# A change to a kernel

A Trainium2 kernel in raw Bass. Each change is traced through the code before it is run; then its result is given, and at the end why.

## The inputs

From the reference program:

~~~python
kernel_name = 'mk_gps_d1_gnn_r8_47cd07'
~~~

The reference program's inputs, by name, type and shape:

~~~text
x: float32 [6250, 256]
src: int32 [106250]
dst: int32 [106250]
edge_attr_256: float32 [106250, 256]
L0_gnn_weights: float32 [512, 256]
L0_gnn_h_bias: float32 [256]
L0_mix_w_qkv: float32 [256, 768]
L0_mix_b_qkv: float32 [768]
L0_mix_kln_g: float32 [32]
L0_mix_kln_b: float32 [32]
L0_mix_vln_g: float32 [32]
L0_mix_vln_b: float32 [32]
L0_mix_w1: float32 [256, 256]
L0_mix_b1: float32 [256]
L0_mix_w2: float32 [256, 256]
L0_mix_b2: float32 [256]
L0_ffn_Wr: float32 [256, 8]
L0_ffn_br: float32 [8]
L0_ffn_W1: float32 [8, 256, 512]
L0_ffn_b1: float32 [8, 512]
L0_ffn_W2: float32 [8, 512, 256]
L0_ffn_b2: float32 [8, 256]
L0_ffn_gamma: float32 [256]
L0_ffn_beta: float32 [256]
~~~

## The kernel

This version passes the check below. Parts that the changes do not touch are left out, as marked.

~~~python
from contextlib import ExitStack
import concourse.bass as bass
from concourse import mybir
ALU = mybir.AluOpType
ACT = mybir.ActivationFunctionType
AX = mybir.AxisListType.X
F32 = mybir.dt.float32
F32R = mybir.dt.float32r
F16 = mybir.dt.float16
I32 = mybir.dt.int32
U32 = mybir.dt.uint32
ds = bass.ds
P = 128
N = 6250
D = 256
E = 106250
KC = D // P
TN = 125
NT = N // TN
CN = 2 * TN
NC = NT // 2
CW = 256
GT = 10
HT = GT // 2
GE = P * GT
NG = -(-E // GE)
LAST = E - GE
W = 128
PASSES = -(-N // W)
NPAD = PASSES * W + W
HEADS = 8
HC = D // HEADS
GR = 2 * HEADS
EX = 8
F = 512
FC = 2 * F // P
EPS = 1e-5
CAPACITY = float(-(-N * 5 // (4 * EX)))
BLK = 10
GAP = 12000
MASKED = 1.0e6
def fin(it, back=0):
    return it + 3 - back
def wait_past(eng, semaphore, value):
    if not (isinstance(value, int) and value <= 0):
        eng.wait_ge(semaphore, value)
def gps_layer(nc, x, src_l, dst_l, edges, wgnn, hbias, w_qkv, wq_t, b_qkv, bq_l, kln_g, kln_b, vln_g, vln_b,
              w1, b1_l, w2, b2, wr, br, fw1, fb1_l, fw2, fb2, gamma, beta, out):
    ctx = ExitStack()
    with ctx:
        def alloc(stack):
            return lambda name, shape, dt=F32: stack.enter_context(nc.sbuf_tensor(name, shape, dt))
        def sem(name):
            return ctx.enter_context(nc.semaphore(name))
        table = nc.dram_tensor("xn_table", [N, 2 * D], F16, kind="Internal").ap()
        base_d = nc.dram_tensor("base_rows", [CN + N, D], F32, kind="Internal").ap()
        deg_d = nc.dram_tensor("deg_row", [1, N], F32, kind="Internal").ap()
# ... lines 58 to 82 left out
        src_sb = sbe("src_sb", [P, NG * GT], I32)
        idx = sbe("idx", [P, 2 * GT], I32)
        gmin = sbe("gmin", [P, NG])
        bcol = sbe("bcol", [NG, 1])
# ... lines 87 to 138 left out
        rst = sbn("rst", [TN, 2, 2])
# ... lines 140 to 184 left out
        bank = [ctx.enter_context(nc.psum_tensor(f"bank{b}", [P, 512], F32)) for b in range(8)]
# ... lines 186 to 188 left out
        zero_blk = acc_y[:, :, :].rearrange("p c n -> p (c n)").rearrange("p (b n) -> p b n", b=NT // BLK)
        dst_i = e32[:, :, :].rearrange("p k d -> p (k d)")[:, 0:NG * GT].bitcast(I32)
        rel_tmp = e32[:, :, :].rearrange("p k d -> p (k d)")[:, NG * GT:2 * NG * GT]
        rel_g = rel[:, :].rearrange("p (g k) -> p g k", k=GT)
        slots = [range(0, HT), range(HT, GT)]
        def wide(ap, n, m):
            return ap.unsqueeze(2).broadcast_to([ap.shape[0], n, m])
        s_dst, s_src, s_wkv, s_par, s_w2 = (sem(f"s_{n}") for n in ("dst", "src", "wkv", "par", "w2"))
        s_x = [sem(f"s_x{b}") for b in range(NT // BLK)]
        s_st, s_mv, s_ps, s_r1, s_xn, s_hi16, s_lo16, s_zero = (sem(f"s_{n}") for n in (
# ... lines 199 to 203 left out
        s_gat = [[sem(f"s_gat{u}{h}") for h in range(2)] for u in range(2)]
        s_idx, s_carry, s_fl, s_flx, s_tp, s_flt, s_pj, s_acc, s_dacc = (sem(f"s_{n}") for n in (
            "idx", "carry", "fl", "flx", "tp", "flt", "pj", "acc", "dacc"))
        s_hot, s_ehi, s_hot16, s_elo, s_edge, s_seg = ([sem(f"s_{n}{h}") for h in range(2)] for n in (
            "hot", "ehi", "hot16", "elo", "edge", "seg"))
# ... lines 209 to 216 left out
        s_pass, s_sums, s_pz, s_br, s_carry_v = (sem(f"s_{n}") for n in ("pass", "sums", "pz", "br", "carry_v"))
        s_dg, s_rw, s_hc, s_np, s_na, s_nd, s_y, s_fs, s_fv, s_sdn, s_rst, s_r2, s_mean = (
            sem(f"s_{n}") for n in ("dg", "rw", "hc", "np", "na", "nd", "y", "fs", "fv", "sdn", "rst", "r2", "mean"))
        s_bl, s_ft, s_fx = ([sem(f"s_{n}{u}") for u in range(2)] for n in ("bl", "ft", "fx"))
        s_rd, s_rp, s_ra, s_rm, s_top = (sem(f"s_{n}") for n in ("rd", "rp", "ra", "rm", "top"))
# ... lines 222 to 229 left out
        PAIRS_KV, PAIRS_MIX, PAIRS_REST = NT // 2, NC // 2, (NG - NT - 2 * (NC // 2) - 4) // 2
        G_MIX = NT + 2
        G_ODD = G_MIX + 2 * PAIRS_MIX
        G_REST = G_ODD + 2
        def schedule(eng, body, between, last=None):
            with eng.Fori(0, PAIRS_KV) as i:
                for u in range(2):
                    body(i * 2 + u, u, i, kv=i * 2 + u)
            between(0)
            for u in range(2):
                body(NT + u, u, NT // 2)
                between(1 + u)
            with eng.Fori(0, PAIRS_MIX) as i:
                for u in range(2):
                    body(i * 2 + (G_MIX + u), u, i + G_MIX // 2, mix=i * 2 + u)
            body(G_ODD, 0, G_ODD // 2, mix=NC - 1)
            body(G_ODD + 1, 1, G_ODD // 2, put=NC - 1)
            with eng.Fori(0, PAIRS_REST - 1) as i:
                for u in range(2):
                    body(i * 2 + (G_REST + u), u, i + G_REST // 2)
            for u in range(2):
                (last or body)(NG - 2 + u, u, NG // 2 - 1, ahead=u == 0)
        def general(eng, body, start=None, epilogue=None, last=None):
            eng.wait_ge(s_rel, 1)
            ok = eng.value_load(ok_i[0:1, 0:1], min_val=0, max_val=1)
            with eng.If(ok < 1):
                with eng.Fori(1, PASSES) as k:
                    if start is not None:
                        start(k)
                    with eng.Fori(0, NG // 2 - 1) as i:
                        for u in range(2):
                            body(k * NG + (i * 2 + u), u, k * (NG // 2) + i, g=i * 2 + u)
                    for u in range(2):
                        (last or body)(k * NG + (NG - 2 + u), u, k * (NG // 2) + (NG // 2 - 1), g=NG - 2 + u, ahead=u == 0)
                if epilogue is not None:
                    epilogue(NG * PASSES)
            if epilogue is not None:
                with eng.Else():
                    epilogue(NG)
        def chunks(eng, step):
            for c in range(2):
                step(c, c, 0)
            with eng.Fori(1, NC // 2 - 1) as i:
                for u in range(2):
                    step(i * 2 + u, u, i)
            for c in range(NC - 3, NC):
                step(c, c % 2, c // 2)
        @block.sync
        def _(sp):
            sp.dma_start(e32[:, :, :].rearrange("p k d -> p (k d)")[:, 0:NG * GT].bitcast(I32), dst_l).then_inc(s_dst, 16)
            for b in range(NT // BLK):
                rows = x[b * BLK * TN:(b + 1) * BLK * TN, :].rearrange("(t p) d -> p t d", p=TN)
                for a, z in ((0, 112), (112, TN)):
                    sp.dma_start(x_all[a:z, b * BLK:(b + 1) * BLK, :], rows[a:z]).then_inc(s_x[b], 16)
            sp.dma_start(src_sb[:, :], src_l).then_inc(s_src, 16)
            for c in range(KC):
                for j in range(2):
# ... lines 287 to 302 left out
            for b in range(NT // BLK):
                sp.wait_ge(s_lo16, b + 1)
                rows = table[b * BLK * TN:(b + 1) * BLK * TN, :].rearrange("(t p) d -> p t d", p=TN)
                o = (b % 2) * BLK
                for a, z in ((0, 112), (112, TN)):
                    sp.dma_start(rows[a:z], gring[a:z, o:o + BLK, :]).then_inc(s_tab[b % 2], 16)
            sp.wait_ge(s_wsplit, 2)
            sp.dma_start(w2_sb, w2.rearrange("(c p) d -> p c d", p=P)).then_inc(s_w2, 16)
            sp.wait_ge(s_rel, 1)
            def load_group(it, u, pair, start, kv, mix):
                rows = edges[ds(start, GE), :].rearrange("(p k) d -> p k d", k=GT)
                if kv is not None:
                    xr = x[ds(kv * TN, TN), :]
                if mix is not None:
                    xr = x[ds(mix * CN, CN), :].rearrange("(t p) d -> p t d", p=TN)
                for h in range(2):
                    part = rows[:, h * HT:(h + 1) * HT, :]
                    sp.wait_ge(s_elo[h], fin(it, 1))
                    sp.dma_start(e32[:, h * HT:(h + 1) * HT, :], part).then_inc(s_e[u][h], 16)
# ... lines 322 to 327 left out
            def body(it, u, pair, kv=None, mix=None, g=None, ahead=True, put=None):
                load_group(it, u, pair, (it if g is None else g) * GE, kv, mix)
            def last(it, u, pair, g=None, ahead=True):
                load_group(it, u, pair, (NG - 2) * GE if u == 0 else LAST, None, None)
            def between(step):
                if step == 2:
                    sp.wait_ge(s_xst, NT + 2)
            schedule(sp, body, between, last)
# ... lines 336 to 342 left out
            def fetch(c, u, i):
                rows = base_d[ds(c * CN + CN, CN), :].rearrange("(t p) d -> p t d", p=TN)
                wait_past(sp, s_bl[u], i * 32)
                for a, z in ((0, 112), (112, TN)):
                    sp.dma_start(x2[a:z, ds(c * 2, 2), :], rows[a:z]).then_inc(s_bl[u], 16)
            fetch(0, 0, 0)
            fetch(1, 1, 0)
            with sp.Fori(1, NC // 2) as i:
                for u in range(2):
                    fetch(i * 2 + u, u, i)
# ... lines 353 to 367 left out
            def store(c, u, i):
                rows = out[ds(c * CN, CN), :].rearrange("(t p) d -> p t d", p=TN)
                sp.wait_ge(s_res[u], i + 1)
                sp.dma_start(rows, res[:, u, :, :]).then_inc(s_out[u], 16)
            with sp.Fori(0, NC // 2) as i:
                for u in range(2):
                    store(i * 2 + u, u, i)
# ... lines 375 to 378 left out
        def _(pool):
# ... lines 380 to 398 left out
            def small(b):
                pool.wait_ge(s_mv, BLK * (b + 1))
                pool.tensor_scalar(ve[:, :], mvs[:, :, 1], EPS, None, ALU.add).then_inc(s_ps, 1)
                if b:
                    pool.wait_ge(s_r1, b)
                pool.tensor_scalar(nm[:, :], mvs[:, :, 0], -1.0, None, ALU.mult).then_inc(s_ps, 1)
                pool.wait_ge(s_ps, 3 * b + 2)
                pool.tensor_tensor(r1[:, ds(b * BLK, BLK)], ve[:, :], half[:, :], ALU.pow).then_inc(s_ps, 1)
                pool.wait_ge(s_ps, 3 * b + 3)
                pool.tensor_tensor(nmr1[:, ds(b * BLK, BLK)], nm[:, :], r1[:, ds(b * BLK, BLK)],
                                   ALU.mult).then_inc(s_r1, 1)
            def zero(b):
                pool.wait_ge(s_lo16, b + 1)
                pool.memset(zero_blk[:, ds(b, 1), :] if not isinstance(b, int) else zero_blk[:, b:b + 1, :],
                            0.0).then_inc(s_zero, 1)
            pool.wait_ge(s_const, 10)
# ... lines 415 to 421 left out
            def body(it, u, pair, kv=None, mix=None, g=None, ahead=True, put=None):
                pool.wait_ge(s_idx, fin(it))
                pool.sem_inc(s_carry, 1)
                for k in range(u * GT, (u + 1) * GT):
                    pool.indirect_dma_start(
                        out=gring[:, k, :], out_offset=None, in_=table,
                        in_offset=bass.IndirectOffsetOnAxis(ap=idx[:, k:k + 1], axis=0),
                    ).then_inc(s_gat[u][k % GT // HT], 16)
            with pool.Fori(0, NG // 2) as i:
                for u in range(2):
                    body(i * 2 + u, u, i)
            general(pool, body)
            pool.sem_inc(s_r2, 4)
            pool.wait_ge(s_sums, 1)
            def scales(c, u, i):
                pool.wait_ge(s_rst, c + 1)
                pool.tensor_copy(r2[:, ds(c * 2, 2)], rst[:, u, :]).then_inc(s_r2, 1)
                pool.tensor_tensor(nmr2[:, ds(c * 2, 2)], nmn[:, u, :], rst[:, u, :], ALU.mult).then_inc(s_r2, 1)
            scales(0, 0, 0)
            with pool.Fori(0, NC // 2) as i:
                for u in range(2):
                    scales(i * 2 + (1 + u), 1 - u, i)
            pool.wait_ge(s_top, 1)
            pool.memset(halfx[:, :], -0.5).then_inc(s_hc, 1)
            pool.wait_ge(s_hc, 1)
            pool.wait_ge(s_b2w, 1)
            pool.wait_ge(s_fb, 16 * 6)
            def residual(c, u, i):
                pool.wait_ge(s_xl2[u], i * 2 + 2)
                wait_past(pool, s_od[u], i)
                pool.tensor_tensor(xlb[:, u, :, :], xl[:, u, :, :], b2w[:, :].unsqueeze(1).broadcast_to([TN, 2, D]),
                                   ALU.add).then_inc(s_xlb[u], 1)
            def step(c, u, i):
                if not (isinstance(c, int) and c + 1 >= NC):
                    residual(c + 1, 1 - u, i + u)
                wait_past(pool, s_res[u], i)
                pool.tensor_tensor(xb[:, u, :, :], x2[:, ds(c * 2, 2), :], berow[:, :].unsqueeze(1).broadcast_to([TN, 2, D]),
                                   ALU.add).then_inc(s_xb[u], 1)
                pool.wait_ge(s_vx, c * 2 + 2)
                wait_past(pool, s_bnx, c)
                pool.tensor_tensor(rx[:, u, :], vex[:, u, :], halfx[:, :], ALU.pow).then_inc(s_rx, 1)
                pool.wait_ge(s_rx, c + 1)
                pool.tensor_tensor(bnx[:, u, :], nmx[:, u, :], rx[:, u, :], ALU.mult).then_inc(s_bnx, 1)
            residual(0, 0, 0)
            chunks(pool, step)
        @block.scalar
        def _(act):
            def copy(o, i):
                return nc.scalar.activation(o, i, ACT.Copy)
# ... lines 471 to 498 left out
            def flush(it, u):
                act.wait_ge(s_seg[1], fin(it, 1))
                act.wait_ge(s_tp, fin(it, 2))
                act.wait_ge(s_pj, fin(it, 2))
                copy(fl[:, :], ps_seg[1 - u][:, D:2 * D]).then_inc(s_fl, 1)
                copy(fl_t[:, 0:KC, :], ps_seg[1 - u][:, 0:D].rearrange("p (c n) -> p c n", c=KC)).then_inc(s_flx, 1)
            def flush_t(it):
                act.wait_ge(s_tp, fin(it, 1))
                copy(fl_t[:, KC:, :], ps_t[:, 0:D].rearrange("p (c n) -> p c n", c=KC)).then_inc(s_flt, 1)
            def epilogue(it):
                flush(it, 0)
                flush_t(it)
            def prepare(it, u, pair, h):
                act.wait_ge(s_e[u][h], 16 * (pair + 1))
                act.wait_ge(s_edge[h], fin(it, 1))
                copy(e_hi[:, h * HT:(h + 1) * HT, :], e32[:, h * HT:(h + 1) * HT, :]).then_inc(s_ehi[h], 1)
            def prepare16(it, h):
                act.wait_ge(s_hot[h], fin(it))
                act.wait_ge(s_seg[h], fin(it, 1))
                act.wait_ge(s_edge[1], fin(it, 1))
                copy(s16[:, h * HT:(h + 1) * HT, :], s32[:, h * HT:(h + 1) * HT, :].bitcast(F32)).then_inc(s_hot16[h], 1)
            def first_half(it, pair):
                prepare(it, 0, pair, 0)
                prepare16(it, 0)
            def body(it, u, pair, kv=None, mix=None, g=None, ahead=True, put=None):
# ... lines 524 to 569 left out
                if ahead:
                    prepare16(it + 1, 0)
            def between(step):
                if step == 2:
                    nc.scalar.activation(tab_in[:, 2:3], tab_in[:, 0:1], ACT.Gelu)
                    act.wait_ge(s_c, 3)
                    copy(m_hi[:, :, :], p_sb[:, :, :]).then_inc(s_ca, 1)
            first_half(0, 0)
            schedule(act, body, between)
            general(act, body, lambda k: first_half(k * NG, k * (NG // 2)), epilogue)
            act.wait_ge(s_sums, 1)
            act.wait_ge(s_nd, 2)
            nc.scalar.activation(degs[:, 1, :], degs[:, 0, :], ACT.Sqrt).then_inc(s_na, 1)
            def stage(c, u, i):
                act.wait_ge(s_ft[u], i + 1)
                copy(y_st[:, u, :, :], acc_y[:, :, ds(c * CN, CN)]).then_inc(s_y, 1)
            def deviation(c, u):
                act.wait_ge(s_fv, c * 2 + 1)
                nc.scalar.activation(sdn[:, u, :], ven[:, u, :], ACT.Sqrt).then_inc(s_sdn, 1)
            stage(0, 0, 0)
            with act.Fori(0, NC // 2) as i:
                for u in range(2):
                    stage(i * 2 + (1 + u), 1 - u, i + u)
                    deviation(i * 2 + u, u)
            deviation(NC - 1, 0)
            act.wait_ge(s_rd, 5)
            nc.scalar.activation(rt[0:1, 2, :], rt[0:1, 1, :], ACT.Exp, bias=rs[0:1, 1:2]).then_inc(s_ra, 1)
            act.wait_ge(s_rd, 16)
            nc.scalar.activation(rt[0:1, 9, :], rt[0:1, 8, :], ACT.Exp, bias=rs[0:1, 5:6]).then_inc(s_ra, 1)
            act.wait_ge(s_rd, 21)
            nc.scalar.activation(rt[0:1, 12, 0:2], rt[0:1, 11, 0:2], ACT.Exp, bias=rs[0:1, 8:9]).then_inc(s_ra, 1)
            for j in range(2):
                act.wait_ge(s_fw1[j], 16)
                copy(fw1_hi[:, :, j * F:(j + 1) * F], fw1_st[:, j, :, :]).then_inc(s_w1h, 1)
            for j in range(2):
                act.wait_ge(s_w2s, j + 1)
                copy(fw2_hi[:, j * (FC // 2):(j + 1) * (FC // 2), :], fw2_st[:, j, :, :]).then_inc(s_w2h, 1)
            act.wait_ge(s_fb, 16 * 6)
            def rows(c, u, i):
                wait_past(act, s_xlb[u], i)
                wait_past(act, s_xtp[u], i)
                for j in range(2):
                    nc.scalar.activation(xl[:, u, j, :], x2[:, ds(c * 2 + j, 1), :], ACT.Identity, bias=nmr2[:, ds(c * 2 + j, 1)],
                                         scale=r2[:, ds(c * 2 + j, 1)]).then_inc(s_xl2[u], 1)
            def rows_hi(c, u, i):
                act.wait_ge(s_xtp[u], i + 1)
                copy(xf_hi[:, :, 0:CN], ps_xt[:, 0:KC * CN].rearrange("p (c n) -> p c n", c=KC)).then_inc(s_xfh, 1)
            def hidden(c, u, i):
                for q in range(FC // 2):
                    act.wait_ge(s_g1, c * (FC // 2) + (q + 1))
                    if not (isinstance(c, int) and c == 0):
                        act.wait_ge(s_hl, c * (FC // 2) + (q + 1 - FC // 2))
                    for f in range(2 * q, 2 * q + 2):
                        nc.scalar.activation(h32[:, f, :], bank[q][:, (f % 2) * CW:(f % 2 + 1) * CW], ACT.Gelu,
                                             bias=fb1c[:, f:f + 1]).then_inc(s_ge, 1)
                    act.wait_ge(s_ge, c * FC + (2 * q + 2))
                    wait_past(act, s_g2[u], i)
                    copy(h_hi[:, u, 2 * q:2 * q + 2, :], h32[:, 2 * q:2 * q + 2, :]).then_inc(s_hh, 1)
            def normed(c, u, i):
                act.wait_ge(s_bnx, c + 1)
                wait_past(act, s_out[u], i * 16)
                for j in range(2):
                    nc.scalar.activation(res[:, u, j, :], o_sb[:, u, j, :], ACT.Identity, bias=bnx[:, u, j:j + 1],
                                         scale=rx[:, u, j:j + 1]).then_inc(s_rn[u], 1)
            def step(c, u, i):
                fixed = isinstance(c, int)
                if not (fixed and c + 2 >= NC):
                    rows(c + 2, u, i + 1)
                if not (fixed and c + 1 >= NC):
                    hidden(c + 1, 1 - u, i + u)
                if not (fixed and c + 2 >= NC):
                    rows_hi(c + 2, u, i + 1)
                if not (fixed and c == 0):
                    normed(c - 1, 1 - u, i + (u - 1))
            rows(0, 0, 0)
            rows_hi(0, 0, 0)
            rows(1, 1, 0)
            hidden(0, 0, 0)
            rows_hi(1, 1, 0)
            chunks(act, step)
            normed(NC - 1, (NC - 1) % 2, NC // 2)
        @block.tensor
        def _(pe):
# ... lines 653 to 674 left out
            def products(hi, lo):
                return ((hi[0], hi[1]), (hi[0], lo[1]), (lo[0], hi[1]))
            def transposes(it):
                pe.wait_ge(s_fl, fin(it, 1))
                pe.wait_ge(s_flt, fin(it, 2))
                for c in range(KC):
                    mm = pe.transpose(ps_t[:, c * W:(c + 1) * W], fl[:, c * P:(c + 1) * P], ident[:, :])
                mm.then_inc(s_tp, 1)
            def project(it):
                pe.wait_ge(s_flx, fin(it, 1))
                pe.wait_ge(s_flt, fin(it, 1))
                pe.wait_ge(s_acc, fin(it, 2))
                for o in range(KC):
                    for c in range(4):
                        mm = pe.matmul(ps_y[:, o * W:(o + 1) * W], lhsT=wg[:, c, o * P:(o + 1) * P], rhs=fl_t[:, c, :],
                                       start=c == 0, stop=c == 3)
                mm.then_inc(s_pj, 1)
            def epilogue(it):
                transposes(it)
                project(it)
            def edge_part(it, u, h):
                pe.wait_ge(s_hot[h], fin(it))
                pe.wait_ge(s_ehi[h], fin(it))
                if h == 1:
                    pe.wait_ge(s_hot16[0], fin(it))
                    pe.wait_ge(s_hot16[1], fin(it))
                    pe.wait_ge(s_dacc, fin(it, 1))
                    for k in range(GT):
                        pe.matmul(ps_deg[0:1, 0:W], lhsT=ones16[:, :], rhs=s16[:, k, :], start=k == 0, stop=k == GT - 1)
                if h == 0:
                    pe.wait_ge(s_flx, fin(it, 2))
# ... lines 706 to 708 left out
                for k in slots[h]:
                    mm = pe.matmul(ps_seg[u][:, D:2 * D], lhsT=s32[:, k, :], rhs=e_lo[:, k, :], start=False, stop=k == GT - 1, skip_group_check=True)
                mm.then_inc(s_edge[h], 1)
            def x_part(it, u, pair, h):
                pe.wait_ge(s_hot16[h], fin(it))
                pe.wait_ge(s_gat[u][h], (pair + 1) * (16 * HT))
                for k in slots[h]:
                    for j in range(2):
                        for c in range(KC):
                            mm = pe.matmul(ps_seg[u][:, c * W:(c + 1) * W], lhsT=gring[:, u * GT + k, j * D + c * P:j * D + (c + 1) * P],
                                           rhs=s16[:, k, :], start=False, stop=k == GT - 1 and j == 1, skip_group_check=True)
                mm.then_inc(s_seg[h], 1)
            def accumulate():
                for h in range(KC):
                    mm = pe.matmul(ps_acc[:, h * P:(h + 1) * P], lhsT=kvn[:, D + h * P:D + (h + 1) * P], rhs=kvn[:, h * P:(h + 1) * P],
                                   start=False, stop=True, skip_group_check=True)
                mm.then_inc(s_kva, 1)
            def body(it, u, pair, kv=None, mix=None, g=None, ahead=True, put=None):
# ... lines 727 to 772 left out
                x_part(it, u, pair, 1)
            def between(step):
                if step == 0:
                    pe.wait_ge(s_kvn, NT + 2)
                    accumulate()
                if step == 1:
                    pe.wait_ge(s_c, 1)
                    for h in range(KC):
                        mm = pe.matmul(ps_kv[:, h * D:(h + 1) * D], lhsT=kv_t[:, h, :], rhs=w1_sb[:, h, :], start=True, stop=True)
                    mm.then_inc(s_cp, 1)
                if step == 2:
                    pe.wait_ge(s_c, 2)
                    pe.wait_ge(s_xlo, NT + 2)
                    for o in range(KC):
                        for c in range(KC):
                            pe.matmul(ps_xt[:, o * D:(o + 1) * D], lhsT=wq_sb[:, c, o * P:(o + 1) * P], rhs=p_sb[:, c, :], start=c == 0, stop=c == KC - 1)
                    for f in range(KC):
                        for c in range(KC):
                            mm = pe.matmul(ps_acc[:, f:f + 1], lhsT=p_sb[:, c, f * P:(f + 1) * P], rhs=bq[:, c:c + 1], start=c == 0, stop=c == KC - 1)
                    mm.then_inc(s_cp, 1)
                    pe.wait_ge(s_c, 6)
                    pe.wait_ge(s_ca, 2)
            schedule(pe, body, between)
            general(pe, body, epilogue=epilogue)
            pe.wait_ge(s_sums, 1)
            pe.wait_ge(s_dg, 32)
            pe.transpose(ps_t[0:TN, 0:NT], deg_t[:, :], ident[0:NT, 0:NT]).then_inc(s_np, 1)
            pe.sem_inc(s_ft[0], 1)
            pe.sem_inc(s_ft[1], 1)
            ps_mean = ps_kv
            pe.wait_ge(s_nd, 1)
            for c in range(KC):
                pe.matmul(ps_mean[0:1, c * P:(c + 1) * P], lhsT=zcol[:, :], rhs=ones[:, :], start=c == 0, stop=True, skip_group_check=True)
            def rows(c, u, i):
                pe.wait_ge(s_y, c + 1)
                pe.wait_ge(s_fx[u], i * 2 + 2)
                for j in range(2):
                    for o in range(KC):
                        mm = pe.transpose(bank[u][0:TN, j * D + o * P:j * D + (o + 1) * P], y_st[:, u, o, j * TN:(j + 1) * TN], ident[:, :])
                mm.then_inc(s_ft[u], 1)
            def mean(c, u):
                pe.wait_ge(s_rst, c + 1)
                for j in range(2):
                    mm = pe.matmul(ps_mean[0:1, 0:D], lhsT=rst[:, u, j:j + 1], rhs=x2[:, ds(c * 2 + j, 1), :], start=False, stop=True, skip_group_check=True)
                mm.then_inc(s_mean, 1)
            rows(0, 0, 0)
            with pe.Fori(0, NC // 2) as i:
                for u in range(2):
                    rows(i * 2 + (1 + u), 1 - u, i + u)
                    mean(i * 2 + u, u)
            mean(NC - 1, 0)
            pe.wait_ge(s_rd, 1)
            pe.matmul(ps_t[0:1, 0:1], lhsT=nsum[:, :], rhs=ones[0:TN, 0:1], start=True, stop=True).then_inc(s_rp, 1)
            pe.wait_ge(s_rd, 2 + 1)
            for c in range(KC):
                mm = pe.matmul(ps_xt[:, c:c + 1], lhsT=mrow[0:1, c * P:(c + 1) * P], rhs=ones[0:1, 0:1], start=True, stop=True)
            mm.then_inc(s_rp, 1)
            pe.wait_ge(s_rm, 1)
            pe.wait_ge(s_rw, 32)
            for c in range(KC):
                mm = pe.matmul(ps_t[0:1, 0:EX], lhsT=mean_c[:, c:c + 1], rhs=wr_sb[:, c, :], start=c == 0, stop=c == KC - 1)
            mm.then_inc(s_rp, 1)
            pe.wait_ge(s_top, 2)
            pe.matmul(ps_y[:, 0:2], lhsT=ones[0:1, :], rhs=rt[0:1, 13, 0:2], start=True, stop=True).then_inc(s_bp, 1)
            pe.wait_ge(s_w2s, 4)
            for j in range(2):
# ... lines 839 to 841 left out
            def turn(c, u, i):
                pe.wait_ge(s_xl2[u], i * 2 + 2)
                wait_past(pe, s_xfl, c)
                for j in range(2):
                    for o in range(KC):
                        mm = pe.transpose(ps_xt[:, o * CN + j * TN:o * CN + (j + 1) * TN], xl[:, u, j, o * P:(o + 1) * P], ident[0:TN, 0:TN])
                mm.then_inc(s_xtp[u], 1)
            def first(c, u, i):
                pe.wait_ge(s_xfh, c + 1)
                pe.wait_ge(s_xfl, c + 1)
                for f in range(FC):
                    q = f // 2
                    if f % 2 == 0 and not (isinstance(c, int) and c == 0):
                        pe.wait_ge(s_ge, c * FC + (2 * q + 2 - FC))
                    ops = [(a[:, k, f * P:(f + 1) * P], b[:, k, :]) for k in range(KC) for a, b in products((fw1_hi, xf_hi), (fw1_lo, xf_lo))]
                    for n, (a, b) in enumerate(ops):
                        mm = pe.matmul(bank[q][:, (f % 2) * CW:(f % 2 + 1) * CW], lhsT=a, rhs=b, start=n == 0, stop=n == len(ops) - 1)
                    if f % 2:
                        mm.then_inc(s_g1, 1)
            def second(c, u, i):
                pe.wait_ge(s_hh, c * (FC // 2) + FC // 2)
                pe.wait_ge(s_hl, c * (FC // 2) + FC // 2)
                wait_past(pe, s_od[u], i)
                for j in range(2):
                    ops = [(a[:, u, f, j * TN:(j + 1) * TN], b[:, f, :]) for f in range(FC) for a, b in products((h_hi, fw2_hi), (h_lo, fw2_lo))]
                    for n, (a, b) in enumerate(ops):
                        mm = pe.matmul(ps_o[u][0:TN, j * D:(j + 1) * D], lhsT=a, rhs=b, start=n == 0, stop=n == len(ops) - 1)
                mm.then_inc(s_g2[u], 1)
            def step(c, u, i):
                fixed = isinstance(c, int)
                if not (fixed and c + 1 >= NC):
                    first(c + 1, 1 - u, i + u)
                if not (fixed and c + 2 >= NC):
                    turn(c + 2, u, i + 1)
                second(c, u, i)
# ... lines 877 to 881 left out
            pe.wait_ge(s_b2w, 1)
            chunks(pe, step)
        @block.vector
        def _(v):
            for s in (s_idx, s_hot[0], s_hot[1], s_elo[0], s_elo[1], s_xlo, s_xc, s_ve, s_kvn, s_hlo, s_b1, s_bs):
                v.sem_inc(s, 2)
            v.sem_inc(s_acc, 1)
# ... lines 889 to 891 left out
            v.memset(brow[:, :], 0).then_inc(s_br, 1)
            def stats(b):
                v.wait_ge(s_x[b], 32)
                if b:
                    v.wait_ge(s_mv, BLK * b)
                for j in range(BLK):
                    v.bn_stats(st6[:, j, :], x_all[:, b * BLK + j, :]).then_inc(s_st, 1)
                if b:
                    v.wait_ge(s_r1, b)
                for j in range(BLK):
                    v.wait_ge(s_st, b * BLK + j + 1)
                    v.bn_aggr(mvs[:, j, :], st6[:, j, :]).then_inc(s_mv, 1)
            def low(b):
                o = (b % 2) * BLK
                v.wait_ge(s_hi16, b + 1)
                v.tensor_tensor(gring[0:TN, o:o + BLK, D:2 * D], x_all[:, b * BLK:(b + 1) * BLK, :], gring[0:TN, o:o + BLK, 0:D],
                                ALU.subtract).then_inc(s_lo16, 1)
            v.wait_ge(s_dst, 16)
            v.tensor_copy(rel[:, :], dst_i).then_inc(s_d, 1)
            v.wait_ge(s_d, 1)
            v.tensor_reduce(gmin[:, :], rel_g, AX, ALU.min).then_inc(s_d, 1)
            v.wait_ge(s_dp, 1)
            v.tensor_reduce(bcol[:, :], ps_t[0:NG, 0:P], AX, ALU.min).then_inc(s_d, 1)
            v.wait_ge(s_d, 3)
            v.tensor_scalar(bcol_w[:, :], ones[0:NG, :], bcol[:, 0:1], None, ALU.mult).then_inc(s_d, 1)
            v.wait_ge(s_dp, 2)
            v.tensor_copy(bwide[:, :], ps_y[:, 0:NG]).then_inc(s_d, 1)
            stats(0)
            stats(1)
            v.wait_ge(s_d, 5)
            v.tensor_tensor(rel_g, rel_g, wide(bwide[:, :], NG, GT), ALU.subtract).then_inc(s_d, 1)
            v.wait_ge(s_d, 6)
            v.scalar_tensor_tensor(rel_tmp, rel[:, :], MASKED / 10, rel[:, :], ALU.is_lt, ALU.mult).then_inc(s_d, 1)
            v.wait_ge(s_d, 7)
            v.tensor_reduce(okc[:, 0:1], rel_tmp, AX, ALU.max).then_inc(s_d, 1)
            stats(2)
            low(0)
            v.wait_ge(s_dp, 3)
            v.tensor_reduce(okc[0:1, 1:2], ps_t[0:1, 0:P], AX, ALU.max).then_inc(s_d, 1)
            v.wait_ge(s_d, 9)
            v.tensor_scalar(okc[0:1, 2:3], okc[0:1, 1:2], float(W), None, ALU.is_lt).then_inc(s_d, 1)
            v.wait_ge(s_d, 10)
            v.tensor_copy(ok_i[:, :], okc[0:1, 2:3]).then_inc(s_d, 1)
            v.wait_ge(s_dp, 4)
            v.tensor_scalar(okc[:, 3:4], ps_xt[:, 0:1], -1.0, 1.0, ALU.mult, ALU.add).then_inc(s_d, 1)
            v.wait_ge(s_d, 12)
            v.tensor_scalar(gmin[:, :], bwide[:, :], okc[:, 3:4], None, ALU.mult).then_inc(s_d, 1)
            v.wait_ge(s_d, 13)
            v.tensor_tensor(rel_g, rel_g, wide(gmin[:, :], NG, GT), ALU.add).then_inc(s_d, 1)
            v.tensor_tensor(bwide[:, :], bwide[:, :], gmin[:, :], ALU.subtract).then_inc(s_d, 1)
            v.wait_ge(s_d, 15)
            v.wait_ge(s_br, 1)
            v.tensor_copy(brow[0:1, 1:NG + 1], bwide[0:1, :]).then_inc(s_rel, 1)
            for b in range(3, NT // BLK):
                low(b - 2)
                stats(b)
            low(NT // BLK - 2)
            low(NT // BLK - 1)
            v.wait_ge(s_iota, 1)
            v.tensor_copy(iota[:, :], iota_i[:, :]).then_inc(s_iota, 1)
            v.wait_ge(s_wkv, 16 * 6)
            wv = wstage[:, :, :].rearrange("p c (g e) -> p (c g) e", e=HC)
            v.tensor_reduce(wmean[:, :], wv, AX, ALU.add).then_inc(s_wprep, 1)
            v.wait_ge(s_wprep, 1)
            v.scalar_tensor_tensor(wv, wide(wmean[:, :], KC * GR, HC), -1.0 / HC, wv, ALU.mult, ALU.add).then_inc(s_wprep, 1)
            bv = bkv[:, :].rearrange("p (g e) -> p g e", e=HC)
            v.tensor_reduce(lnst[:, 0, :], bv, AX, ALU.add).then_inc(s_wprep, 1)
            v.wait_ge(s_wprep, 3)
            v.scalar_tensor_tensor(bv, wide(lnst[:, 0, :], GR, HC), -1.0 / HC, bv, ALU.mult, ALU.add).then_inc(s_wprep, 1)
            v.wait_ge(s_par, 16 * 11)
            v.tensor_tensor(brows[:, :], brows[:, :], hrows[:, :], ALU.add).then_inc(s_br, 1)
            v.wait_ge(s_wsplit, 1)
            v.tensor_tensor(wkv_lo[:, :, :], wstage[:, :, :], wkv_hi[:, :, :].bitcast(F32), ALU.subtract).then_inc(s_wsplit, 1)
            v.wait_ge(s_rel, 1)
            v.wait_ge(s_iota, 2)
            v.wait_ge(s_wprep, 4)
            v.wait_ge(s_br, 2)
            v.wait_ge(s_pz, 2)
            v.wait_ge(s_zero, 1 + NT // BLK)
            def take(g, u):
                v.tensor_copy(idx[:, u * GT:(u + 1) * GT], src_sb[:, ds(g * GT, GT)]).then_inc(s_idx, 1)
            def one_hot(it, g, h):
                a, z = h * HT, (h + 1) * HT
                v.wait_ge(s_edge[h], fin(it, 1))
                v.wait_ge(s_hot16[h], fin(it, 1))
                v.tensor_tensor(s32[:, a:z, :], iota[:, :].unsqueeze(1).broadcast_to([P, HT, W]),
                                rel[:, ds(g * GT + a, HT)].unsqueeze(2).broadcast_to([P, HT, W]), ALU.is_equal).then_inc(s_hot[h], 1)
            def low_edges(it, h):
                a, z = h * HT, (h + 1) * HT
                v.wait_ge(s_ehi[h], fin(it))
                v.tensor_tensor(e_lo[:, a:z, :], e32[:, a:z, :], e_hi[:, a:z, :].bitcast(F32), ALU.subtract).then_inc(s_elo[h], 1)
            def degrees(it, g):
                b = v.value_load(brow[0:1, ds(g, 1)], min_val=0, max_val=NPAD - W)
                v.wait_ge(s_seg[1], fin(it, 1))
                v.wait_ge(s_dacc, fin(it, 2))
                v.tensor_tensor(deg_row[0:1, ds(b, W)], deg_row[0:1, ds(b, W)], ps_deg[0:1, 0:W], ALU.add).then_inc(s_dacc, 1)
                return b
            def flush(it, b):
                v.wait_ge(s_pj, fin(it, 1))
                v.wait_ge(s_acc, fin(it, 2))
                v.tensor_tensor(acc_y[:, :, ds(b, W)], acc_y[:, :, ds(b, W)], ps_y[:, 0:KC * W].rearrange("p (c n) -> p c n", c=KC),
                                ALU.add).then_inc(s_acc, 1)
            def body(it, u, pair, kv=None, mix=None, g=None, ahead=True, put=None):
# ... lines 995 to 1002 left out
                if ahead:
                    take(g + 1, 1 - u)
                if kv is not None:
                    v.wait_ge(s_xhi, fin(kv))
# ... lines 1007 to 1040 left out
                if mix is not None:
                    v.wait_ge(s_b1, mix * 2 + 4)
                    v.wait_ge(s_mp, fin(mix))
                    v.tensor_tensor(xch[:, u, :, :], xch[:, u, :, :], ps_acc[0:TN, :].rearrange("p (t d) -> p t d", t=2), ALU.add).then_inc(s_bs, 1)
            def between(step):
                if step == 0:
                    v.wait_ge(s_kva, NT + 3)
                    v.wait_ge(s_mask, 1 + P // HC)
                    v.tensor_tensor(kv_t[:, :, :], ps_acc[:, 0:KC * P].rearrange("p (c n) -> p c n", c=KC),
                                    block_mask[:, :].unsqueeze(1).broadcast_to([P, KC, P]), ALU.mult).then_inc(s_c, 1)
                if step == 1:
                    v.wait_ge(s_cp, 1)
                    v.tensor_copy(p_sb[:, :, :], ps_kv[:, :].rearrange("p (c n) -> p c n", c=KC)).then_inc(s_c, 1)
                if step == 2:
                    v.wait_ge(s_cp, 2)
                    v.tensor_tensor(p_sb[:, :, :], ps_xt[:, :].rearrange("p (c n) -> p c n", c=KC), w1_sb[:, :, :], ALU.add).then_inc(s_c, 1)
                    v.tensor_tensor(bm[:, :], ps_acc[:, 0:KC], b1c[:, :], ALU.add).then_inc(s_c, 1)
                    v.tensor_tensor(w2_lo[:, :, :], w2_sb, w2_hi[:, :, :].bitcast(F32), ALU.subtract).then_inc(s_c, 1)
                    v.wait_ge(s_ca, 2)
                    v.wait_ge(s_c, 3)
                    v.tensor_tensor(m_lo[:, :, :], p_sb[:, :, :], m_hi[:, :, :].bitcast(F32), ALU.subtract).then_inc(s_c, 1)
            def start(k):
                for h in range(2):
                    v.wait_ge(s_hot[h], fin(k * NG, 1))
                v.wait_ge(s_seg[1], fin(k * NG, 2))
                v.tensor_scalar(rel[:, :], rel[:, :], -float(W), None, ALU.add).then_inc(s_pass, 1)
                v.tensor_copy(brow[0:1, 0:1], brow[0:1, NG:NG + 1]).then_inc(s_pass, 1)
                v.wait_ge(s_pass, k * 3 - 1)
                v.tensor_scalar(brow[0:1, 1:NG + 1], brow[0:1, 1:NG + 1], W, None, ALU.add).then_inc(s_pass, 1)
                v.wait_ge(s_pass, k * 3)
                v.sem_inc(s_carry_v, 1)
                first_half(k * NG)
            def first_half(it):
                take(0, 0)
                one_hot(it, 0, 0)
                low_edges(it, 0)
            def epilogue(it):
                flush(it, degrees(it, NG))
                v.wait_ge(s_dacc, fin(it, 1))
                v.wait_ge(s_acc, fin(it, 1))
                v.sem_inc(s_sums, 1)
            v.wait_ge(s_src, 16)
            first_half(0)
            schedule(v, body, between)
            general(v, body, start, epilogue)
            v.sem_inc(s_fx[0], 2)
            v.sem_inc(s_fx[1], 2)
            v.memset(zcol[:, :], 0.0).then_inc(s_nd, 1)
            v.wait_ge(s_np, 1)
            v.tensor_scalar(degs[:, 0, :], ps_t[0:TN, 0:NT], 1.0, None, ALU.max).then_inc(s_nd, 1)
            v.wait_ge(s_na, 1)
            v.reciprocal(degs[:, 2, :], degs[:, 1, :]).then_inc(s_nd, 1)
            v.wait_ge(s_nd, 3)
            v.scalar_tensor_tensor(norm[:, :], ps_t[0:TN, 0:NT], 0.0, degs[:, 2, :], ALU.is_gt, ALU.mult).then_inc(s_nd, 1)
            v.wait_ge(s_nd, 4)
            def rows(c, u, i):
                v.wait_ge(s_bl[u], i * 32 + 32)
                v.wait_ge(s_ft[u], i + 2)
                for j in range(2):
                    t = c * 2 + j
                    v.scalar_tensor_tensor(x2[:, ds(t, 1), :], bank[u][0:TN, j * D:(j + 1) * D].unsqueeze(1), norm[:, ds(t, 1)],
                                           x2[:, ds(t, 1), :], ALU.mult, ALU.add).then_inc(s_fx[u], 1)
                for j in range(2):
                    v.wait_ge(s_fx[u], i * 2 + (j + 3))
                    v.sem_inc(s_carry_v, 1)
                    v.bn_stats(st6n[:, j, :], x2[:, ds(c * 2 + j, 1), :]).then_inc(s_fs, 1)
                for j in range(2):
                    v.wait_ge(s_fs, c * 4 + (j + 1))
                    wait_past(v, s_fv, c * 2)
                    v.sem_inc(s_carry_v, 1)
                    v.bn_aggr(mvn[:, j, :], st6n[:, j, :]).then_inc(s_fs, 1)
                v.wait_ge(s_fs, c * 4 + 4)
                v.wait_ge(s_r2, c * 2 + 2)
                v.tensor_scalar(ven[:, u, :], mvn[:, :, 1], EPS, None, ALU.add).then_inc(s_fv, 1)
                v.tensor_scalar(nmn[:, u, :], mvn[:, :, 0], -1.0, None, ALU.mult).then_inc(s_fv, 1)
            def inverse(c, u):
                v.wait_ge(s_sdn, c + 1)
                v.reciprocal(rst[:, u, :], sdn[:, u, :]).then_inc(s_rst, 1)
            rows(0, 0, 0)
            with v.Fori(0, NC // 2) as i:
                for u in range(2):
                    rows(i * 2 + (1 + u), 1 - u, i + u)
                    inverse(i * 2 + u, u)
            inverse(NC - 1, 0)
            row = lambda n: rt[0:1, n, :]
            one = lambda n: rs[0:1, n:n + 1]
            v.wait_ge(s_r2, 2 * NC + 4)
            v.tensor_reduce(nsum[:, :], nmr2[:, :], AX, ALU.add).then_inc(s_rd, 1)
            v.wait_ge(s_rp, 1)
            v.tensor_copy(one(0), ps_t[0:1, 0:1]).then_inc(s_rd, 1)
            v.wait_ge(s_rd, 2)
            v.wait_ge(s_mean, NC)
            v.tensor_scalar(mrow[:, :], ps_kv[0:1, 0:D], one(0), 1.0 / N, ALU.add, ALU.mult).then_inc(s_rd, 1)
            v.wait_ge(s_rp, 2)
            v.tensor_copy(mean_c[:, :], ps_xt[:, 0:KC]).then_inc(s_rm, 1)
            v.wait_ge(s_rp, 3)
            v.wait_ge(s_rw, 32)
            v.tensor_tensor(row(1), ps_t[0:1, 0:EX], row(0), ALU.add).then_inc(s_rd, 1)
            v.wait_ge(s_rd, 4)
            v.tensor_reduce(one(1), row(1), AX, ALU.max, negate=True).then_inc(s_rd, 1)
            def softmax_rest(exps, total, inverse, result, n, m=EX):
                v.tensor_reduce(total, exps[:, 0:m], AX, ALU.add).then_inc(s_rd, 1)
                v.wait_ge(s_rd, n)
                v.reciprocal(inverse, total).then_inc(s_rd, 1)
                v.wait_ge(s_rd, n + 1)
                v.tensor_scalar(result[:, 0:m], exps[:, 0:m], inverse, None, ALU.mult).then_inc(s_rd, 1)
                v.wait_ge(s_rd, n + 2)
            v.wait_ge(s_ra, 1)
# ... lines 1149 to 1185 left out
            def rows_lo(c, u, i):
                v.wait_ge(s_xfh, c + 1)
                v.tensor_tensor(xf_lo[:, :, 0:CN], ps_xt[:, 0:KC * CN].rearrange("p (c n) -> p c n", c=KC), xf_hi[:, :, 0:CN].bitcast(F32),
                                ALU.subtract).then_inc(s_xfl, 1)
            def hidden(c, u, i):
                for q in range(FC // 2):
                    v.wait_ge(s_hh, c * (FC // 2) + (q + 1))
                    v.tensor_tensor(h_lo[:, u, 2 * q:2 * q + 2, :], h32[:, 2 * q:2 * q + 2, :], h_hi[:, u, 2 * q:2 * q + 2, :].bitcast(F32),
                                    ALU.subtract).then_inc(s_hl, 1)
# ... lines 1195 to 1212 left out
            def finish(c, u, i):
                v.wait_ge(s_rn[u], i * 2 + 2)
                v.tensor_tensor(res[:, u, :, :], res[:, u, :, :], grow[:, :].unsqueeze(1).broadcast_to([TN, 2, D]), ALU.mult).then_inc(s_rg[u], 1)
                v.wait_ge(s_rg[u], i + 1)
                v.wait_ge(s_xb[u], i + 1)
                v.tensor_tensor(res[:, u, :, :], res[:, u, :, :], xb[:, u, :, :], ALU.add).then_inc(s_res[u], 1)
            def step(c, u, i):
                fixed = isinstance(c, int)
                if not (fixed and c + 1 >= NC):
                    hidden(c + 1, 1 - u, i + u)
                if not (fixed and c + 2 >= NC):
                    rows_lo(c + 2, u, i + 1)
                if not (fixed and c == 0):
                    finish(c - 1, 1 - u, i + (u - 1))
                added(c, u, i)
# ... lines 1228 to 1239 left out
            rows_lo(1, 1, 0)
            chunks(v, step)
            finish(NC - 1, (NC - 1) % 2, NC // 2)
_ARGS = (("x", "x"), ("src_l", None), ("dst_l", None), ("edges", "edge_attr_256"), ("wgnn", "L0_gnn_weights"),
# ... lines 1244 to 1248 left out
def kernel(**inputs):
    import numpy as np
    import concourse.bacc as bacc
    from concourse.bass_utils import run_bass_kernel_spmd
    starts = [g * GE for g in range(NG - 1)] + [LAST]
    edge_of = np.array(starts)[None, :, None] + np.arange(P)[:, None, None] * GT + np.arange(GT)[None, None, :]
    dst = np.ascontiguousarray(np.asarray(inputs["dst"])[edge_of])
    repeated = edge_of[:, -1, :] < (NG - 1) * GE
    dst[:, -1, :][repeated] = int(MASKED)
    src = np.asarray(inputs["src"])[edge_of]
    w_qkv = np.asarray(inputs["L0_mix_w_qkv"])
# ... lines 1260 to 1266 left out
    for name, source in _ARGS:
        a = np.ascontiguousarray(laid[name] if source is None else np.asarray(inputs[source]))
        arrays[name] = a
        args.append(nc.dram_tensor(name, a.shape, mybir.dt.from_np(a.dtype), kind="ExternalInput").ap())
    out = nc.dram_tensor("out", (N, D), F32, kind="ExternalOutput").ap()
# ... lines 1272 to 1275 left out
~~~

## The check

Each version is built for the chip and then run in the instruction-level simulator with its race detector on. The run must end, and the outputs must be finite and agree with the reference within bounds. A version can fail by a data race, a semaphore race, a deadlock, NaN or inf, wrong values, a read of memory that it has not written, or a refusal by the build. The simulator fills memory that was never written with NaN and refuses most reads of bytes that still belong to an earlier tile. The race detector takes semaphore waits and drains, with what follows from them, as order. Queue order serves between TensorE's matmuls and transposes, except in the row-tile case below; on another engine it does not order a compute instruction's write after an earlier compute instruction's read, whatever the distance. It also counts as data races, when nothing orders them, two engines on one PSUM bank and 32-partition quadrant, reads included; two matmuls from different row tiles of one tiling mode into one bank and quadrant; and two Pool instructions in which different Q7 cores both read or both write the same 16 partitions, the cores being counted from each operand's start partition. A wait on an engine's compute instruction covers its earlier compute instructions. Most reads of SBUF or PSUM bytes last written under another tensor's name are refused, padding included.

## Change 1, to the kernel above

~~~diff
--- before.py
+++ after.py
@@ -266,6 +266,12 @@
             if epilogue is not None:
                 with eng.Else():
                     epilogue(NG)
+        def node_chunks(eng, step):
+            with eng.Fori(0, NC // 2 - 1) as i:
+                for u in range(2):
+                    step(i * 2 + u, u, i)
+            for c in range(NC - 3, NC):
+                step(c, c % 2, c // 2)
         def chunks(eng, step):
             for c in range(2):
                 step(c, c, 0)
@@ -437,10 +443,7 @@
                 pool.wait_ge(s_rst, c + 1)
                 pool.tensor_copy(r2[:, ds(c * 2, 2)], rst[:, u, :]).then_inc(s_r2, 1)
                 pool.tensor_tensor(nmr2[:, ds(c * 2, 2)], nmn[:, u, :], rst[:, u, :], ALU.mult).then_inc(s_r2, 1)
-            scales(0, 0, 0)
-            with pool.Fori(0, NC // 2) as i:
-                for u in range(2):
-                    scales(i * 2 + (1 + u), 1 - u, i)
+            node_chunks(pool, scales)
             pool.wait_ge(s_top, 1)
             pool.memset(halfx[:, :], -0.5).then_inc(s_hc, 1)
             pool.wait_ge(s_hc, 1)
@@ -586,12 +589,13 @@
             def deviation(c, u):
                 act.wait_ge(s_fv, c * 2 + 1)
                 nc.scalar.activation(sdn[:, u, :], ven[:, u, :], ACT.Sqrt).then_inc(s_sdn, 1)
+            def step(c, u, i):
+                if not (isinstance(c, int) and c + 2 >= NC):
+                    stage(c + 2, u, i + 1)
+                deviation(c, u)
             stage(0, 0, 0)
-            with act.Fori(0, NC // 2) as i:
-                for u in range(2):
-                    stage(i * 2 + (1 + u), 1 - u, i + u)
-                    deviation(i * 2 + u, u)
-            deviation(NC - 1, 0)
+            stage(1, 1, 0)
+            node_chunks(act, step)
             act.wait_ge(s_rd, 5)
             nc.scalar.activation(rt[0:1, 2, :], rt[0:1, 1, :], ACT.Exp, bias=rs[0:1, 1:2]).then_inc(s_ra, 1)
             act.wait_ge(s_rd, 16)
@@ -799,6 +803,7 @@
             pe.transpose(ps_t[0:TN, 0:NT], deg_t[:, :], ident[0:NT, 0:NT]).then_inc(s_np, 1)
             pe.sem_inc(s_ft[0], 1)
             pe.sem_inc(s_ft[1], 1)
+            pe.sem_inc(s_mean, 2)
             ps_mean = ps_kv
             pe.wait_ge(s_nd, 1)
             for c in range(KC):
@@ -815,12 +820,13 @@
                 for j in range(2):
                     mm = pe.matmul(ps_mean[0:1, 0:D], lhsT=rst[:, u, j:j + 1], rhs=x2[:, ds(c * 2 + j, 1), :], start=False, stop=True, skip_group_check=True)
                 mm.then_inc(s_mean, 1)
+            def step(c, u, i):
+                if not (isinstance(c, int) and c + 2 >= NC):
+                    rows(c + 2, u, i + 1)
+                mean(c, u)
             rows(0, 0, 0)
-            with pe.Fori(0, NC // 2) as i:
-                for u in range(2):
-                    rows(i * 2 + (1 + u), 1 - u, i + u)
-                    mean(i * 2 + u, u)
-            mean(NC - 1, 0)
+            rows(1, 1, 0)
+            node_chunks(pe, step)
             pe.wait_ge(s_rd, 1)
             pe.matmul(ps_t[0:1, 0:1], lhsT=nsum[:, :], rhs=ones[0:TN, 0:1], start=True, stop=True).then_inc(s_rp, 1)
             pe.wait_ge(s_rd, 2 + 1)
@@ -916,6 +922,8 @@
             v.tensor_scalar(bcol_w[:, :], ones[0:NG, :], bcol[:, 0:1], None, ALU.mult).then_inc(s_d, 1)
             v.wait_ge(s_dp, 2)
             v.tensor_copy(bwide[:, :], ps_y[:, 0:NG]).then_inc(s_d, 1)
+            def take(g, u):
+                v.tensor_copy(idx[:, u * GT:(u + 1) * GT], src_sb[:, ds(g * GT, GT)]).then_inc(s_idx, 1)
             stats(0)
             stats(1)
             v.wait_ge(s_d, 5)
@@ -926,6 +934,7 @@
             v.tensor_reduce(okc[:, 0:1], rel_tmp, AX, ALU.max).then_inc(s_d, 1)
             stats(2)
             low(0)
+            stats(3)
             v.wait_ge(s_dp, 3)
             v.tensor_reduce(okc[0:1, 1:2], ps_t[0:1, 0:P], AX, ALU.max).then_inc(s_d, 1)
             v.wait_ge(s_d, 9)
@@ -942,11 +951,13 @@
             v.wait_ge(s_d, 15)
             v.wait_ge(s_br, 1)
             v.tensor_copy(brow[0:1, 1:NG + 1], bwide[0:1, :]).then_inc(s_rel, 1)
-            for b in range(3, NT // BLK):
-                low(b - 2)
-                stats(b)
-            low(NT // BLK - 2)
-            low(NT // BLK - 1)
+            low(1)
+            stats(4)
+            low(2)
+            v.wait_ge(s_src, 16)
+            take(0, 0)
+            low(3)
+            low(4)
             v.wait_ge(s_iota, 1)
             v.tensor_copy(iota[:, :], iota_i[:, :]).then_inc(s_iota, 1)
             v.wait_ge(s_wkv, 16 * 6)
@@ -968,8 +979,6 @@
             v.wait_ge(s_br, 2)
             v.wait_ge(s_pz, 2)
             v.wait_ge(s_zero, 1 + NT // BLK)
-            def take(g, u):
-                v.tensor_copy(idx[:, u * GT:(u + 1) * GT], src_sb[:, ds(g * GT, GT)]).then_inc(s_idx, 1)
             def one_hot(it, g, h):
                 a, z = h * HT, (h + 1) * HT
                 v.wait_ge(s_edge[h], fin(it, 1))
@@ -1069,9 +1078,9 @@
                 v.tensor_scalar(brow[0:1, 1:NG + 1], brow[0:1, 1:NG + 1], W, None, ALU.add).then_inc(s_pass, 1)
                 v.wait_ge(s_pass, k * 3)
                 v.sem_inc(s_carry_v, 1)
+                take(0, 0)
                 first_half(k * NG)
             def first_half(it):
-                take(0, 0)
                 one_hot(it, 0, 0)
                 low_edges(it, 0)
             def epilogue(it):
@@ -1079,7 +1088,6 @@
                 v.wait_ge(s_dacc, fin(it, 1))
                 v.wait_ge(s_acc, fin(it, 1))
                 v.sem_inc(s_sums, 1)
-            v.wait_ge(s_src, 16)
             first_half(0)
             schedule(v, body, between)
             general(v, body, start, epilogue)
@@ -1115,13 +1123,14 @@
                 v.tensor_scalar(nmn[:, u, :], mvn[:, :, 0], -1.0, None, ALU.mult).then_inc(s_fv, 1)
             def inverse(c, u):
                 v.wait_ge(s_sdn, c + 1)
+                v.wait_ge(s_mean, c + 1)
                 v.reciprocal(rst[:, u, :], sdn[:, u, :]).then_inc(s_rst, 1)
+            def step(c, u, i):
+                if not (isinstance(c, int) and c + 1 >= NC):
+                    rows(c + 1, 1 - u, i + u)
+                inverse(c, u)
             rows(0, 0, 0)
-            with v.Fori(0, NC // 2) as i:
-                for u in range(2):
-                    rows(i * 2 + (1 + u), 1 - u, i + u)
-                    inverse(i * 2 + u, u)
-            inverse(NC - 1, 0)
+            node_chunks(v, step)
             row = lambda n: rt[0:1, n, :]
             one = lambda n: rs[0:1, n:n + 1]
             v.wait_ge(s_r2, 2 * NC + 4)
@@ -1129,7 +1138,7 @@
             v.wait_ge(s_rp, 1)
             v.tensor_copy(one(0), ps_t[0:1, 0:1]).then_inc(s_rd, 1)
             v.wait_ge(s_rd, 2)
-            v.wait_ge(s_mean, NC)
+            v.wait_ge(s_mean, NC + 2)
             v.tensor_scalar(mrow[:, :], ps_kv[0:1, 0:D], one(0), 1.0 / N, ALU.add, ALU.mult).then_inc(s_rd, 1)
             v.wait_ge(s_rp, 2)
             v.tensor_copy(mean_c[:, :], ps_xt[:, 0:KC]).then_inc(s_rm, 1)
~~~

### Trace

1. The hunks, in order.
 - `node_chunks` is added: `Fori(0, NC // 2 - 1)`, then three fixed steps.
 - Pool `scales` runs under it (r2, nmr2; s_rst, s_r2).
 - ScalarE: `stage` runs two chunks ahead (y_st, acc_y; s_ft, s_y), followed by `deviation` (sdn; s_fv, s_sdn).
 - TensorE: `pe.sem_inc(s_mean, 2)` is added, and `rows` runs two ahead of `mean` (bank[0], bank[1], ps_kv).
 - VectorE setup: `take` is defined earlier; `stats(3)` and `stats(4)` move earlier; `take(0, 0)` and its s_src wait move before `low(3)`; `start(k)` gets its own `take`.
 - VectorE node phase: `inverse` waits on s_mean, `rows`/`inverse` go under `node_chunks`, and the final wait becomes `NC + 2`.

2. Trip counts. NT = 50, so NC = 25. The loop has 11 trips, c = 0..21; the tail is c = 22, 23, 24 with u = 0, 1, 0 and i = 11, 11, 12. Every chunk appears once. In the loop `c + 2` reaches 23, and tail step 22 handles chunk 24. VectorE's `rows(c + 1, 1 - u, i + u)` gives (1,1,0), (2,0,1), ..., (24,0,12). Counts agree.

3. Can y_st be overwritten early? `stage(2, 0, 1)` waits `s_ft[0] >= 2`: the initial 1 plus TensorE `rows(0)`. A middle case, `stage(12, 0, 6)`, waits for 7: 1 plus chunks 0,2,..,10. The last, `stage(24, 0, 12)`, waits for 13: 1 plus the twelve chunks 0..22. Each follows the last read of its half. `act.wait_ge(s_ft[u], i + 1)` closes it.

4. Can TensorE overwrite a bank that VectorE still reads? `rows(1, 1, 0)` needs `s_fx[1] >= 2`, the initial amount. `rows(2, 0, 1)` needs `s_fx[0] >= 4`, so both reads of bank[0] for chunk 0 are done. `rows(24, 0, 12)` needs 26 = 2 + 2·12. VectorE reads chunk c after `s_ft[u] >= i + 2`, which counts that chunk's transpose. No PSUM collision arises in these two banks. Which banks stand behind ps_kv and ps_t is in left-out lines; `rows` and `mean` keep their targets.

5. Is rst overwritten while `mean` or `scales` reads it? `inverse(2)` rewrites half 0 and needs `s_mean >= 3`: 2 plus `mean(0)`. `inverse(12)` needs 13, so means 0..10 are done; `inverse(24)` needs 25, so means 0..22. For Pool, `rows(c)` on VectorE precedes `inverse(c)` and waits `s_r2 >= 2c + 2`; with the initial 4 that means `scales(0..c-2)`. Both readers of the half are covered. The final `NC + 2` = 27 is 2 + 25.

6. Are ven, nmn and sdn safe? VectorE `rows(c)` waits for `scales(c - 2)`, which followed `inverse(c - 2)`, which followed `deviation(c - 2)` through s_sdn. `deviation(c)` rewrites sdn after `s_fv >= 2c + 1`, issued by VectorE after `inverse(c - 2)`; the wait covers the earlier reciprocal. Closed by those two waits.

7. Is there a cycle in the node phase? ScalarE runs stages 0, 1, 2. TensorE runs rows 0, 1 and, after VectorE `rows(0)`, rows 2. VectorE runs rows 0, rows 1, then `inverse(0)` with s_sdn 1 from `deviation(0)` and s_mean already 2. TensorE `mean(0)` then has s_rst 1. In general TensorE `mean(c)` needs VectorE `inverse(c)`, which needs TensorE rows(c+1), earlier on its queue, and `mean(c-2)`, also earlier. At the end, stage 24 needs only transpose 22, and means 23 and 24 need inverses whose rows 24 transpose was issued before `mean(22)`. No cycle.

8. Could the s_mean increments race? Both kinds come from TensorE. The `sem_inc` precedes `mean(0)` in its stream, and `mean(0)` itself waits for `inverse(0)`, whose wait for 1 the initial increment meets. Waits for 3 and above need completed matmuls, whose increments fire on completion. Closed by `mm.then_inc(s_mean, 1)`.

9. Does moving stats break a buffer? `stats(3)` waits `s_mv >= 30` before reusing st6, and `s_r1 >= 3` before reusing mvs, so `small(2)` is finished. `stats(4)` waits for 40 and 4. Neither increments s_d, so the waits 9..15 keep their numbers; s_mv keeps its order 31..40, 41..50. Each `stats(b)` still precedes `low(b)`.

10. Can the new stats order deadlock? `stats(3)` now precedes `low(1)`, so Pool `small(2)` must not sit behind `zero(1)`; `stats(4)` needs `small(3)` ahead of `zero(2)`. The calls of `small` and `zero` are in left-out lines. The printed body of `small` waits only on s_mv, s_r1 and s_ps, all served by stats already issued. Nothing printed shows a cycle; a doubt stays.

11. Does the early `take(0, 0)` let Pool gather too soon? s_idx starts at 2, so the first gather's `fin(0)` = 3 is now met before `low(3)` and `low(4)`. The gather reads `table` and writes gring, which `low` and the table stores still use. The previous take followed VectorE waits on s_rel, s_iota, s_wprep, s_br, s_pz and s_zero. Those show all lows done through s_zero, but none printed is on s_tab, so they did not by themselves order the last table stores before the gathers. That order must come from Pool's left-out lines, where a wait for all stores would also cover both remaining lows, since SP stores block b only after `s_lo16 >= b + 1`. The printed lines leave no other source, though the wait itself is not visible.

12. Is take's data ready? `v.wait_ge(s_src, 16)` moved with it, so src_sb has landed; the Trainium skill's DMA page says only the full 16 means that. idx is written under its own name. In later passes `take(0, 0)` still precedes `first_half`, and s_idx still rises once per group. `degrees` and `one_hot` read neither. The VectorE s_zero and s_pz waits still precede `first_half(0)`.

13. Operands and names. No new operand shape or engine appears; `take` is defined before both uses, and each `step` is called before a later redefinition.

14. Weighing: no fault is found in the printed lines. The riskiest access is the reciprocal that rewrites rst, closed by `v.wait_ge(s_mean, c + 1)` against `mean` and by `v.wait_ge(s_r2, c * 2 + 2)` against Pool. Remaining risk lies in Pool's unseen order (steps 10 and 11). The forecast is a pass.

Verdict before the run: it passes the check (chance of passing: 85 in 100).

### Result

The version passed the check.

## Why change 1 passed

A near version failed with a data race:

~~~text
RaceCondition: Single-core race (core 0)
WRITE(rst) without proper synchronization with prior op READ(rst) which is PE instruction #8095, but this WRITE is only synchronized with PE instructions through #8094.
Prior Instruction I-4310 :  PE Matmult wait:S[s_rst]>=23 out=[dt.float32@bank6_set:[[512, 1], [1, 256]]] in=[dt.float32@x2_set+11264:[[12800, 125], [1, 256]], dt.float32@rst_set:[[4, 125], [1, 1]]] start_tensor_calc=False stop_tensor_calc=True tile_size=(128, 32) tile_position=(0, 0) 
Current Instruction I-6599 : DVE Reciprocal wait:S[s_sdn]>=25 out=[dt.float32@rst_set:[[4, 125], [1, 2]]] in=[dt.float32@sdn_set:[[4, 125], [1, 2]]]  update:S[s_rst]++1
~~~

From that version to this one:

~~~diff
--- before.py
+++ after.py
@@ -804,4 +804,5 @@
             pe.sem_inc(s_ft[0], 1)
             pe.sem_inc(s_ft[1], 1)
+            pe.sem_inc(s_mean, 2)
             ps_mean = ps_kv
             pe.wait_ge(s_nd, 1)
@@ -1123,4 +1124,5 @@
             def inverse(c, u):
                 v.wait_ge(s_sdn, c + 1)
+                v.wait_ge(s_mean, c + 1)
                 v.reciprocal(rst[:, u, :], sdn[:, u, :]).then_inc(s_rst, 1)
             def step(c, u, i):
@@ -1137,5 +1139,5 @@
             v.tensor_copy(one(0), ps_t[0:1, 0:1]).then_inc(s_rd, 1)
             v.wait_ge(s_rd, 2)
-            v.wait_ge(s_mean, NC)
+            v.wait_ge(s_mean, NC + 2)
             v.tensor_scalar(mrow[:, :], ps_kv[0:1, 0:D], one(0), 1.0 / N, ALU.add, ALU.mult).then_inc(s_rd, 1)
             v.wait_ge(s_rp, 2)
~~~

The weakest point is the last rewrite of `rst`: `inverse(24)` against `mean(22)`, both with u = 0. TensorE now issues `rows(c + 2)` before `mean(c)`. Up to c = 23, `inverse(c)` follows VectorE `rows(c + 1)`, whose s_ft wait names a transpose issued after `mean(c - 2)`. `inverse(24)` has no rows(25). Its latest transpose, rows(24), comes from step 22, ahead of `mean(22)`, so it does not cover that read.

The near version's message shows exactly this pair. Its Matmult waits `S[s_rst]>=23` and reads x2_set+11264 = 44·256, so it is j = 0 of `mean(22)`. Its Reciprocal waits `S[s_sdn]>=25`, which is `inverse(24)`. The read is PE #8095; order reached only #8094.

This version adds `v.wait_ge(s_mean, c + 1)`. With `pe.sem_inc(s_mean, 2)`, 25 means 23 finished means, 0..22. The two initial increments let inverses 0 and 1 through, and `NC + 2` keeps the final wait complete. The rule is in the check: a write needs a wait after an earlier read by another engine; a wait on an engine's compute instruction covers its earlier compute instructions, not later ones.

In the kernel before the change the same lines were safe: rows(24) was issued after `mean(22)`.

On a chip. No chip run of this version is shown, and a pass in the simulator leaves that open.

The trace in hindsight. Step 5 decided it: `s_mean >= 25` at `inverse(24)` is 2 plus means 0..22, and its counts 3, 13 and 25 recount correctly. Step 7 stated the order that makes the wait necessary, "rows 24 transpose was issued before `mean(22)`", but did not draw that consequence. The riskiest access named in step 14 and its closing line against `mean` are the ones the near version's race confirms; that race says nothing of the `s_r2` line.

Step 13 is false in "before both uses": `take` has three printed call sites, the setup `take(0, 0)`, the one in `start(k)`, and `take(g + 1, 1 - u)` in `body`; all follow the definition. Step 10 is false in "all served by stats already issued": of the three semaphores only s_mv is raised by `stats`; in the printed lines s_ps and s_r1 are raised by Pool's own `small`.

Steps 10 and 11 rested on left-out Pool lines, step 4 partly on bank assignments not printed. The pass settles for the simulator that the moved stats cause no deadlock and that the early take brings no reported race.

To carry over. When a change issues a producer further ahead of a reader on one queue, check the last trip, where the next producer's wait no longer exists: see whether the buffer's rewrite still waits on the last read of that buffer half, or on a compute instruction the reading engine issued after it.
